# A change to a kernel

A Trainium2 kernel in Tile. Each change is traced through the code before it is run; then its result is given, and at the end why.

## The inputs

From the reference program:

~~~python
kernel_name = 'mk_conv_preact_d4_conv_nchw128_6a3816'
~~~

The reference program's inputs, by name, type and shape:

~~~text
x: float32 [8, 128, 96, 96]
L0_conv_dw_w: float32 [128, 1, 3, 3]
L0_conv_dw_b: float32 [128]
L0_conv_gn_w: float32 [128]
L0_conv_gn_b: float32 [128]
L0_conv_om_w: float32 [216, 128]
L0_conv_om_b: float32 [216]
L1_conv_kernel: float32 [128, 128, 3, 3]
L2_conv_weight: float32 [128, 1, 3, 3]
L2_conv_alpha_x: float32 []
L2_conv_alpha_w: float32 []
L3_conv_kernel: float32 [128, 9, 1, 128]
L3_conv_bias: float32 [128]
~~~

## The kernel

This version passes the check below. Parts that the changes do not touch are left out, as marked.

~~~python
import bisect
import heapq
from contextlib import ExitStack
from types import SimpleNamespace
import concourse.bass as bass
import concourse.tile as tile
from concourse import mybir
from concourse._compat import with_exitstack
from concourse.bass import ds
F32 = mybir.dt.float32
I32 = mybir.dt.int32
AF = mybir.ActivationFunctionType
ALU = mybir.AluOpType
AX = mybir.AxisListType
PSUM = bass.MemoryType.PSUM
DRAM = bass.MemoryType.DRAM
P = 128
NG = 8
GC = P // NG
K2 = 9
GK = NG * K2
RS = 2
NR = 3
RB = 4
CB = 2
CR = RB * CB
TAPS1 = (((3, 4), 7),)
TAPS2 = (((2, 2), 12), ((2, 2), 11))
SIGN_AT, SG, MINUS, TAP, QTAP = -34, 1.55, 3.95, 0.93, 0.82
POOL_AT, MERGE_AT, ACC_AT, LAST_AT = -15, 20, 10, 10
PE_AT, PE_PACE = 10, 3.2
DVE_AT, DVE_PACE = -40, 0.8
L1_AT, L1_PACE = -4, 5.0
SUM_AT = 2
STATS_AT = 59
KEEP12 = 14.0
LAG12 = 4
LG = 4
GN_EPS = 1e-5
# ... lines 40 to 46 stand in the diff
X1_AT, OM_STEP, SLOT_AT = -140, 4.0, 35
BEHIND, AHEAD, CONV_BEHIND = 40, 60, 40
HOLD, BEHIND1 = False, 40
GATE, SLOTS_FROM = 12, 0
LAST_ON_POOL, EACH_ON_POOL, POOL_W = (4, 7, 10, 13, 16, 19, 22), (16,), 20
PAIR, FROM_CHUNK = 1, 6
STATS_ON_ACT, STATS_LATE = True, 0
class Buf:
    def __init__(self, pool):
        self.pool, self.tile, self.left = pool, None, 0
class Pool:
    def __init__(self, tiles, in_order):
        self.tiles, self.free, self.in_order = tiles, list(range(len(tiles))), in_order
        self.made, self.given = 0, 0
class Plan:
    HOP = 0.06
    LATE = ("DVE", "POOL")
    SWITCH, KEEP = 0.1, 0.0
    def __init__(self):
        self.pools, self.tasks = {}, []
    def pool(self, name, tiles, in_order=True):
        self.pools[name] = Pool(tiles, in_order)
    def buf(self, name):
        b = Buf(self.pools[name])
        b.number = b.pool.made
        b.pool.made += 1
        return b
    def task(self, engine, cost, fn, deps, prio, uses=(), lag=0.05, shape=None, gap=0.0, first=-1e9, move=0.0):
        t = SimpleNamespace(engine=engine, cost=cost, fn=fn, prio=prio, uses=list(uses), lag=lag, after=[], shape=shape, gap=gap, first=first, move=move)
        t.number, t.wait = len(self.tasks), len(deps)
        for d in deps:
            d.after.append(t)
        for b in t.uses:
            b.left += 1
        self.tasks.append(t)
        return t
    def takes(self, t):
        need = {}
        for b in t.uses:
            if b.tile is None:
                n = need[b.pool] = need.get(b.pool, 0) + 1
# ... lines 88 to 90 left out
    def order(self):
        ready, busy, shape, events, done = {}, {}, {}, [], []
# ... lines 93 to 104 left out
        while True:
            started = True
            while started:
                started = False
                for e, q in ready.items():
# ... lines 110 to 112 left out
                    for k, (prio, _, t) in enumerate(q):
                        if pick is not None and prio > q[pick][0] + self.KEEP:
                            break
                        same = t.shape is None or t.shape == shape.get(e)
# ... lines 117 to 124 left out
                    if t.shape is not None:
                        cost += self.SWITCH if t.shape != shape.get(e) else 0.0
                        shape[e] = t.shape
# ... lines 128 to 192 left out
):
    nc = tc.nc
    N, _, H, W = x.shape
    HW = H * W
    NCH = H // CR
    FB = RB * W
    FC = CR * W
    KT = k3.shape[1]
    PAD3 = KT // 2
    assert H % CR == 0 and FB <= 512
    NB, HC = 2, P // 2
    YB, BR = 16, H // 16
    NQ, QC = 4, P // 4
    def half(j):
        return slice(j * HC, (j + 1) * HC)
    def quarter(j):
        return slice(j * QC, (j + 1) * QC)
# ... lines 210 to 212 left out
    def put_off(to, ap):
        def load():
            with nc.allow_non_contiguous_dma(reason="a few values per partition"):
                nc.sync.dma_start(to, ap)
        late.append(load)
    def load_const(ap, shape, name):
        t = const.tile(shape, F32, name=name)
# ... lines 220 to 223 left out
    idr = const.tile([P, QC], F32, name="idr")
# ... lines 225 to 227 left out
    for r in range(NQ):
        soon.append(lambda r=r: nc.scalar.dma_start(idr[quarter(r), :], c_ident[:QC, :QC]))
        put_off(
            gm4[quarter(r), :].rearrange("c (b k) -> c b k", k=QC), c_gmean[:QC, :QC].unsqueeze(1).to_broadcast([QC, NQ, QC])
        )
    for j in range(NB):
        for b in range(2):
            soon.append(lambda j=j, b=b: nc.scalar.dma_start(
                gmq[quarter(2 * j + b), half(j)].rearrange("c (e k) -> c e k", k=QC),
                c_gmean[:QC, :QC].unsqueeze(1).to_broadcast([QC, 2, QC]),
            ))
    amean = load_const(c_amean, [P, P], "amean")
    w2s = load_const(w2, [P, K2], "w2s")
# ... lines 241 to 245 left out
    dww = load_const(dw_w, [P, K2], "dww")
# ... lines 247 to 254 left out
    def norm_coefs(pool, psum, stats, mean_of, sc, bi, weight=None, bias=None):
# ... lines 256 to 288 left out
    def bank_view(ap):
        return ap[:, :, :FB].rearrange("p b (r w) -> p b r w", w=W)
# ... lines 291 to 294 left out
    def diagonals(pool, weights, name):
        dg = pool.tile([P, K2, P], F32, name=name)
        for t in range(K2):
            nc.vector.tensor_scalar(dg[:, t, :], ident[:], weights[:, t : t + 1], None, ALU.mult)
        return dg
    def layer0_image(x_img, xn, x1, dwd, pool, psum):
# ... lines 301 to 314 left out
        for c in range(NCH):
            ps = psum.tile([P, CB, 512], F32, name="ps_dw", tag="pm")
            for b in range(CB):
                r = c * CR + b * RB
                for t in range(K2):
                    r0, c0 = RS - 1 + r + t // 3, RS - 1 + t % 3
                    nc.tensor.matmul(
                        ps[:, b, :FB],
# ... lines 323 to 325 left out
                        stop=(t == K2 - 1),
                    )
            cols = x1[:, c * FC : (c + 1) * FC]
            nc.scalar.activation(
                cols.rearrange("p (b f) -> p b f", f=FB), ps[:, :, :FB], AF.Identity, bias=dwb[:]
            )
            for b in range(CB):
                nc.vector.bn_stats(st1[:, c * CB + b, :], x1[:, c * FC + b * FB : c * FC + (b + 1) * FB])
# ... lines 334 to 341 left out
    HB = H // NB
    RP = 1
    XR, XW = HB + 2 * RP, W + 2 * RS
    NST = HB // RB
    NF, NQ = 4, 4
    GR = 3 * K2
    HM = NG * GR // 2
    NS = 2 * RS + 1
    flag = const.tile([1, 1], I32, name="flag")
    xmean = const.tile([P, N], F32, name="xmean")
    with ExitStack() as ph:
# ... lines 353 to 357 left out
        xnd = dram.tile([N, BR, YB + 1, P, XW], F32, name="xnd")
        tmp = wp.tile([P, 6, W], F32, name="tmp")
        flat_tmp = tmp[:].rearrange("p k w -> p (k w)")
        dwq, dwp = (
            flat_tmp[:, 4 * P + k * NB * K2 : 4 * P + (k + 1) * NB * K2].rearrange("p (j t) -> p j t", j=NB) for k in range(2)
        )
        dwbq = wp.tile([P, 2], F32, name="dwbq")
        for a in range(2):
            for e in range(2):
                soon.append(lambda a=a, e=e: nc.scalar.dma_start(
                    dwq[quarter(2 * a + e), :, :], dw_w.rearrange("(j h c) t -> h c j t", h=2, c=QC)[a]
                ))
                put_off(dwbq[quarter(2 * a + e), :], dw_b.rearrange("(j h c) o -> j c (h o)", h=2, c=QC)[a])
        gq = flat_tmp[:, 2 * P : 4 * P].rearrange("p (j c) -> p j c", j=NB)
        for a in range(2):
            for e in range(2):
                put_off(gq[quarter(2 * a + e), :, :], c_gmean.rearrange("(j h c) k -> h c j k", h=2, c=QC)[a])
        junk = wp.tile([P, NB, FB], F32, name="junk")
        zero = flat_tmp[:, : RS * XW]
        nc.gpsimd.memset(zero, 0.0)
        dwn = wp.tile([P, NB, 3, 2, QC], F32, name="dwn")
        dwo = wp.tile([P, NB, 3, QC], F32, name="dwo")
        xq = wp.tile([P, XR, NB, XW], F32, name="xq")
        nc.gpsimd.memset(xq[:, :RP, :, :], 0.0)
        nc.gpsimd.memset(xq[:, XR - RP :, :, :], 0.0)
        nc.gpsimd.memset(xq[:, RP : XR - RP, :, :RS], 0.0)
        nc.gpsimd.memset(xq[:, RP : XR - RP, :, RS + W :], 0.0)
        ysum = wp.tile([P, N, 3, BR], F32, name="ysum")
        yq = wp.tile([P, 3], F32, name="yq")
        beyond = wp.tile([P, 2 * N * BR], F32, name="beyond")
        nc.vector.memset(beyond[:], 0.0)
        omg = wp.tile([P, NG * GR], F32, name="omg")
        ombc = wp.tile([P, 2], F32, name="ombc")
        one = wp.tile([1, 1], F32, name="one")
        nc.vector.memset(one[:], 1.0)
        gp8 = wp.tile([P, NG], F32, name="gp8")
        gc8 = wp.tile([P, NB, NG], F32, name="gc8")
        maskf = wp.tile([P, NF], F32, name="maskf")
        Lx = wp.tile([P, NB, YB, NG], F32, name="Lx")
        LyT = wp.tile([P, P], F32, name="LyT")
        sdds = [wp.tile([P, NF, 32], F32, name=f"sdd{k}") for k in range(2)]
        rvs = wp.tile([P, NB, NF], F32, name="rvs")
        sdp = wp.tile([P, NF], F32, name="sdp")
        plan = Plan()
# ... lines 402 to 409 stand in the diff
            pool = pp if psum else wp
            tiles = [pool.tile(shape, F32, name=f"{'ps_' if psum else ''}{name}{k}") for k in range(n)]
            plan.pool(name, tiles, in_order=in_order)
            if name == "y":
                spare = tiles[0][:].rearrange("p q f -> p (q f)")[:, : 6 * W].rearrange("p (k w) -> p k w", w=W)
            if name == "wx":
                bias_in, bias_by_g = (tiles[1][0:1, 0, j].rearrange("p s w -> p (s w)")[:, : 3 * GK] for j in range(2))
                put_off(bias_in, om_b.rearrange("k r -> (k r)").unsqueeze(0))
        def load_rows(i, lo, hi, on=nc.sync, hs=range(2)):
            for h in hs:
                for p in range(2):
                    for j in range(NB):
                        on.dma_start(
                            xq[quarter(2 * h + p), RP + lo : RP + hi, j, RS : RS + W],
                            x[i, j * HC + h * QC : j * HC + (h + 1) * QC, 2 * lo + p : 2 * hi : 2, :],
                        )
        free_rows, first_om = {}, []
        smalls = []
        for i in range(2):
            smalls.append({
                name: wp.tile([P, n], F32, name=f"{name}{i}")
                for name, n in (
                    ("st", NB * NST * 6), ("mv", 2 * NB), ("mean", NB), ("d", NB), ("sd", NB), ("sc", NB), ("bi", NB),
                    ("st1", 3 * NST), ("mv1", 2), ("d1", 8), ("mean1", 1), ("v1", 1), ("sd1", 1), ("scp", 1), ("bip", 1),
                )
            })
        maps = []
        def make_maps(at):
            v = nc.vector
            by_g = lambda t: t.rearrange("p (g c) -> p g c", g=NG)
            def masks():
                v.tensor_reduce(gp8[:], by_g(gmean[:]), AX.X, ALU.add)
                v.tensor_reduce(gc8[:], gq.rearrange("p j (g c) -> p j g c", g=NG), AX.X, ALU.add)
                v.tensor_reduce(
# ... lines 444 to 456 left out
            def places():
                for f in range(NF):
                    v.tensor_scalar(
                        gq[:, 0, f * 32 : (f + 1) * 32].rearrange("p (y g) -> p y g", g=NG),
                        gp8[:].unsqueeze(1).to_broadcast([P, NQ, NG]), maskf[:, f : f + 1], None, ALU.mult,
# ... lines 462 to 466 left out
            t = plan.task(
                "PE", 0.4, lambda: nc.tensor.transpose(b1.tile[:, 0, :P], gq[:, 0, :], ident[:]), [t], at, uses=[b1], lag=0.2,
# ... lines 469 to 476 left out
            t = plan.task("PE", 0.4, bias_rows, [first], at, uses=[b], lag=0.2)
            maps.append(plan.task("DVE", 0.2, lambda: v.tensor_copy(ombc[:HM, :], b.tile[:HM, 0, 0:2]), [t], at, uses=[b]))
        def paced(behind):
            def task(engine, cost, fn, deps, prio, **more):
                return plan.task(engine, cost, fn, deps, prio + behind, **more)
            return task
        def image(i, at, before=()):
# ... lines 484 to 487 left out
            for m in range(0, NST, step):
                rows = (m * RB, (m + step) * RB)
                deps = [t for k in range(m - 1, m + step + 1) for t in free_rows.get((i - 1, k), [])] + list(before)
                when = at + LOAD_AT + 3 * m
                if i:
                    deps += first_om if i == 1 and m >= GATE else []
                    loads += [[task("SP", 5.0, lambda r=rows: load_rows(i, *r), deps, when, lag=0.6, move=3.4)]] * step
# ... lines 495 to 511 left out
            def start_off():
                nc.scalar.activation(off[:, 0], sums[:, 0, :, 0], AF.Identity, scale=-1.0 / (2 * FB))
            prev = []
            for m in range(NST // 2 if on_act else 0):
                for k in range(2):
                    for j in range(NB):
                        t = task(
                            "ACT", 1.12, lambda k=k, m=m, j=j: total_of(k, m, j), loads[2 * m] + prev,
                            at + LOAD_AT + 8 + 6 * m + STATS_LATE,
                        )
                        stats.append(t)
                    if m == k == 0:
                        prev = [task("ACT", 0.25, start_off, stats, at + LOAD_AT + 8 + STATS_LATE)]
            for m in range(0 if on_act else NST):
                for j in range(NB):
                    stats.append(task(
# ... lines 528 to 531 left out
                        loads[m], at + LOAD_AT + 8 + 3 * m,
# ... lines 533 to 535 left out
            def aggr():
                if on_act:
                    n = 1.0 / (NST * FB)
# ... lines 539 to 563 left out
            t = plan.task(
                "PE", 0.7, lambda: means(b1.tile), [t, *ready], -1e6, uses=[b1], lag=0.1,
# ... lines 566 to 568 left out
            t = plan.task(
                "PE", 0.4, lambda: nc.tensor.matmul(b2.tile[:, 0, 0:NB], gmq[:], d[:], start=True, stop=True),
# ... lines 571 to 591 left out
            when = at + NORM_AT + 40
            t = plan.task("ACT", 0.5, spread, [coefs, *maps, *placed[-1:]] + residuals.get(i - 2, []), when)
            b5 = plan.buf("w")
            t = plan.task("PE", 0.5, lambda: to_places(b5.tile), [t], when, uses=[b5], lag=0.2)
            placed.append(plan.task("ACT", 1.2, lambda: diagonal(b5.tile), [t], when, uses=[b5]))
# ... lines 597 to 601 left out
            for k, a in enumerate(todo):
                norms.append(task(
                    "ACT", 0.7, lambda a=a: norm(*a), [coefs], at + NORM_AT + 1.5 * k
# ... lines 605 to 613 left out
            for e in range(BR):
                t = task("SP", 4.0, lambda e=e: copy_rows(e), norms, at + (COPY_AT if i else COPY_LATE) + 5 * e, lag=2.2, move=3.9, **({} if i else {"first": COPY_FROM + 4 * e}))
                copied.setdefault(i, []).append(t)
            for k in range(NST):
                free_rows[i, k] = list(copied[i])
            st1 = small["st1"][:].rearrange("p (k c) -> p k c", k=3)
            outs, stats1 = [], []
            for c in range(NST):
                ps = plan.buf("s" if i == 0 and c % 2 else "w")
                need = (norms[: NB * (c + 2)] if c < NST - 1 else norms) + (ready if i == 0 else [])
                prev = []
                def near(t, ps=ps, c=c):
                    r0, c0 = RP + c * RB, RS - 1 + t
                    for j in range(NB):
                        for h in range(2):
                            nc.tensor.matmul(
                                ps.tile[half(j), h, :FB],
                                dwn[half(h), j, t].rearrange("p e c -> p (e c)"),
                                xq[half(h), r0 : r0 + RB, j, c0 : c0 + W],
                                start=(t == 0),
                                stop=False,
                            )
                def over(t, ps=ps, c=c):
                    c0 = RS - 1 + t
                    for j in range(NB):
                        for p in range(2):
                            r0 = RP + c * RB + 1 - 2 * p
                            for h in range(2):
                                of = quarter(2 * h + p)
                                nc.tensor.matmul(
                                    ps.tile[quarter(2 * j + 1 - p), h, :FB],
                                    dwo[of, j, t],
                                    xq[of, r0 : r0 + RB, j, c0 : c0 + W],
                                    start=False,
# ... lines 648 to 658 stand in the diff
                        free_rows[i, k] = free_rows[i, k] + prev
                x1 = plan.buf("x1")
                def evict(c=c, x1=x1, ps=ps):
                    for h in range(2):
                        nc.scalar.activation(
                            x1.tile[:, h, :], ps.tile[:, h, :FB], AF.Identity, accum_out=st1[:, h, c : c + 1]
                        )
                ev = plan.task("ACT", 1.5, evict, prev, when + 16 - AHEAD, uses=[ps, x1])
                stats1.append(plan.task(
                    "ACT", 0.97,
                    lambda c=c, x1=x1: nc.scalar.activation(
                        junk[:], x1.tile[:], AF.Square, accum_out=st1[:, 2, c : c + 1]
                    ),
                    [ev], when + 18, uses=[x1],
                ))
                def store(c=c, x1=x1):
                    for j in range(NB):
                        for p in range(2):
                            nc.sync.dma_start(
                                x1d[i, j, p].rearrange("(h c) k w -> c h (k w)", h=2)[:, :, c * FB : (c + 1) * FB],
                                x1.tile[quarter(2 * j + p), :, :],
                            )
                outs.append(plan.task("SP", 2.4, store, [ev], when + 18, uses=[x1], lag=2.2, move=1.3))
            mv1, mean1, v1, sd1, scp, bip = (small[k] for k in ("mv1", "mean1", "v1", "sd1", "scp", "bip"))
            d1, mb, sq = (small["d1"][:, a:b] for a, b in ((0, 3), (3, 5), (5, 8)))
            n1 = NST * FB
            def aggr1():
                nc.vector.tensor_reduce(d1, st1, AX.X, ALU.add)
                nc.vector.scalar_tensor_tensor(mb, d1[:, 0:2], 1.0 / n1, dwbq[:], ALU.mult, ALU.add)
            def spread1():
                nc.scalar.activation(sq[:, 0:2], d1[:, 0:2], AF.Square, scale=1.0 / n1, accum_out=sq[:, 2:3])
                nc.scalar.activation(mv1[:, 0:1], d1[:, 2:3], AF.Identity, scale=1.0 / n1)
                nc.scalar.activation(mv1[:, 1:2], sq[:, 2:3], AF.Identity, bias=mv1[:, 0:1], scale=-1.0)
            def sum1(ps):
# ... lines 693 to 706 left out
            when = -1e6
            g = plan.task("DVE", 0.3, aggr1, [*stats1, *constants], when)
            t = plan.task("ACT", 0.7, spread1, [g], when, lag=0.1)
            b3 = plan.buf("w")
            u = plan.task("PE", 0.5, lambda: sum1(b3.tile), [g, *constants], when, uses=[b3])
            t = plan.task("DVE", 0.5, lambda: mid1(b3.tile), [t, u], when, uses=[b3])
            b4 = plan.buf("w")
            t = plan.task(
                "PE", 0.4, lambda: nc.tensor.matmul(b4.tile[:, 0, 0:1], amean[:], v1[:], start=True, stop=True),
                [t], when, uses=[b4],
            )
            t = plan.task(
                "ACT", 1.6, lambda: nc.scalar.activation(sd1[:], b4.tile[:, 0, 0:1], AF.Sqrt, bias=eps[:], scale=0.5),
                [t], when, uses=[b4],
            )
            t = plan.task("DVE", 0.8, lambda: end1(b4.tile), [t], when, uses=[b4])
            slots = {}
            for j in range(BR + 2 * RS):
                slots[j] = plan.buf("xs")
                first = max(j - 2 * RS, 0)
                need = copied[i] + zeros[i]
                when = CH * (i * BR + first) + SHIFT * (j - first) - SLOT_AT
                slots[j].load = task(
# ... lines 730 to 734 left out
                    need, when, uses=[slots[j]], lag=0.6, move=2.4,
                )
            return outs, t, scp, bip, slots
        def chunk(i, dy, made):
            outs, coefs1, scp, bip, slots = made
            n = i * BR + dy
            at = CH * n
# ... lines 742 to 751 left out
            om = plan.buf("om")
            kept = []
            for m in range(2):
                oe = plan.buf("oe")
                evs = []
                for h in range(2):
                    ps = plan.buf("w")
                    def project(ps=ps, m=m, h=h):
                        rows = x1.tile[:].rearrange("p y w -> p (y w)")
                        for b in range(CB):
                            f0 = (h * CB + b) * FB
                            nc.tensor.matmul(
                                ps.tile[:HM, b, :FB], omg[:, m * HM : (m + 1) * HM], rows[:, f0 : f0 + FB], start=True, stop=True
                            )
                    when = at + X1_AT + 9 + OM_STEP * (2 * m + h)
                    t = task("PE", 1.35, project, [ge, *maps], when, uses=[ps, x1], lag=0.5, shape=P)
                    evs.append(plan.task(
                        "ACT", 0.95,
                        lambda ps=ps, oe=oe, m=m, h=h: nc.scalar.activation(
                            oe.tile[:HM].rearrange("p y w -> p (y w)")[:, h * FC : (h + 1) * FC].rearrange("p (b f) -> p b f", b=CB),
                            ps.tile[:HM, :, :FB], AF.Identity, bias=ombc[:HM, m : m + 1],
                        ),
                        [t], when + 2 - AHEAD, uses=[ps, oe],
# ... lines 775 to 780 left out
            moved = [plan.task(
                "SP", 0.6,
                lambda: nc.sync.dma_start(
                    om.tile[:].rearrange("p a k w -> p (a k w)"),
                    omd[n].rearrange("y (g k) w -> (y g) (k w)", g=NG),
                ),
                kept, at + X1_AT + 25, uses=[om], lag=0.6, move=4.6,
            )]
            if n == 0:
                first_om[:] = moved
                for j in range(SLOTS_FROM, BR + 2 * RS):
                    moved[0].after.append(slots[j].load)
                    slots[j].load.wait += 1
            wx = plan.buf("wx")
            cols = lambda ap: ap.rearrange("p k w -> p (k w)")
            tent = {}
            for a, name in ((1, "ty"), (0, "tx")):
                t0, tm, tp = (plan.buf(name) for _ in range(3))
                tent[a] = {0: t0, -1: tm, 1: tp}
                offs = lambda a=a: om.tile[:, a]
                fns = (
                    (lambda o=offs, t=t0: nc.scalar.activation(t.tile[:], o(), AF.Abs), [t0, om]),
# ... lines 803 to 809 left out
                    (lambda o=offs, t=tm: nc.scalar.activation(t.tile[:], o(), AF.Relu, scale=-1.0), [tm, om]),
                    (lambda o=offs, t=tp: nc.scalar.activation(t.tile[:], o(), AF.Relu), [tp, om]),
                )
                prev = []
                for k, (fn, uses) in enumerate(fns):
                    prev = [plan.task("ACT", 1.2 if k == 1 else 0.98, fn, moved + prev, at + X1_AT + 33 + 6 * (1 - a) + k, uses=uses)]
                    tent[a, k] = prev[0]
# ... lines 817 to 821 left out
            def build(where, size, fn, uses, deps=()):
                on, engine, per, over, scratch = where
                steps[0] += 1
                return [plan.task(
                    engine, over + per * size, lambda: fn(on, scratch), list(deps), at + X1_AT + 36 + steps[0], uses=uses, lag=0.1,
                )]
            on_pool = (nc.gpsimd, "POOL", 2.14e-3 * W, 0.19, tmp[:])
            on_dve = (nc.vector, "DVE", 1.1e-3 * W, 0.1, spare)
            def shift(where, d, t):
                ty, v = tent[1][d], d + 1
                t = build(
                    where, K2, lambda on, s: on.tensor_tensor(ty.tile[:], ty.tile[:], om.tile[:, 2], ALU.mult), [ty, om],
                    [tent[1, step[d]], *t],
                )
                tx = tent[0][0]
                t = build(
                    where, K2,
                    lambda on, s: on.tensor_tensor(
                        flat(wx.tile[:, v, :, 1 : NS - 1]), flat(grid(tx)), flat(grid(ty)), ALU.mult
                    ),
                    [tx, ty, wx], [tent[0, 2], *t],
                )
                for e, end_k, end_s, ks, ss in ((-1, 0, 0, 1, 1), (1, 2, NS - 1, 0, 2)):
                    te = tent[0][e]
                    t = build(
                        where, 3,
                        lambda on, s, te=te, end_k=end_k, end_s=end_s: on.tensor_tensor(
                            wx.tile[:, v, :, end_s], grid(te)[:, :, end_k], grid(ty)[:, :, end_k], ALU.mult
                        ),
                        [te, ty, wx], [tent[0, step[e]], *t],
                    )
                    def inner(on, scratch, te=te, ks=ks, ss=ss):
                        part = scratch.rearrange("p (y x) w -> p y (x w)", y=3)
                        on.tensor_tensor(part, flat(grid(te)[:, :, ks : ks + 2]), flat(grid(ty)[:, :, ks : ks + 2]), ALU.mult)
                        to = flat(wx.tile[:, v, :, ss : ss + 2])
                        on.tensor_tensor(to, to, part, ALU.add)
                    t = build(where, 12, inner, [te, ty, wx], t)
                return t
            def fold(where, to, of, first, deps):
                def add(on, scratch):
                    rows = lambda d, a: wx.tile[:, d, a : a + 2].rearrange("p y x w -> p (y x w)")
                    on.tensor_tensor(rows(1, to), rows(1, to), rows(first, of), ALU.add)
                return build(where, 2 * NS, add, [wx], deps)
# ... lines 865 to 870 left out
            known = (up, upper, lower, lower, lower)
            total = plan.buf("s")
            adds = []
            def add_all(weights, of, first, last):
                for r in range(NQ):
                    for f in range(NF):
                        rows32 = slice(32 * r, 32 * r + 32)
                        nc.tensor.matmul(
                            total.tile[32 * f : 32 * f + 32, r, :FB], weights(rows32, f), of(rows32, f), start=first, stop=last
# ... lines 880 to 882 left out
            adds.append(plan.task(
                "PE", 0.83,
# ... lines 885 to 889 left out
                [mid.load, placed[i]], at, uses=[total, mid], lag=0.5, shape=32,
# ... lines 891 to 894 left out
            for sy in range(NS):
                wb = plan.buf("wb")
                d, y = places[sy]
                cp = plan.task(
                    "ACT", 0.62,
                    lambda wb=wb, d=d, y=y: nc.scalar.activation(
                        wb.tile[:, : NS * W], wx.tile[:, d, y].rearrange("p x w -> p (x w)"), AF.Identity
                    ),
                    known[sy], at + SHIFT * (sy - 1) - AHEAD, uses=[wb, wx], lag=0.1,
                )
                slot = slots[dy + sy]
                last_chunk = n == N * BR - 1
                on_pool_k = LAST_ON_POOL if last_chunk else EACH_ON_POOL if n >= FROM_CHUNK else ()
                sx = 0
                while sx < NS:
                    shared = k in on_pool_k
                    m = PAIR if not shared and sx + PAIR <= NS and not any(k + e in on_pool_k for e in range(PAIR)) else 1
                    pr = plan.buf(("oe" if last_chunk else "oe") if shared else "pr")
                    when = at + SHIFT * sy + SHIFT / NS * sx
                    def mul(wb=wb, pr=pr, slot=slot, sx=sx, m=m):
                        rows = slot.tile[:, :, sx : sx + W]
                        parts, *free = rows.ap
                        nc.vector.tensor_tensor(
                            pr.tile[:, :m],
                            wb.tile[:, sx * W : (sx + m) * W].rearrange("p (s w) -> p s w", s=m).unsqueeze(2).to_broadcast([P, m, GC, W]),
                            bass.AP(rows.tensor, rows.offset, [parts, [1, m], *free]),
                            ALU.mult,
                        ) if m > 1 else nc.vector.tensor_tensor(
                            pr.tile[:, 0],
                            wb.tile[:, sx * W : (sx + 1) * W].unsqueeze(1).to_broadcast([P, GC, W]),
                            rows,
                            ALU.mult,
                        )
                    def mul_pool(pr=pr, slot=slot, sx=sx, d=d, y=y):
                        nc.gpsimd.tensor_tensor(
                            pr.tile[:],
                            wx.tile[:, d, y, sx].unsqueeze(1).to_broadcast([P, GC, W]),
                            slot.tile[:, :, sx : sx + W],
# ... lines 933 to 939 stand in the diff
                        k += 1
                        adds.append(plan.task(
                            "PE", 0.82,
                            lambda pr=pr, last=(k == NS * NS), e=e, shared=shared: add_all(
                                lambda rows32, f: idr[rows32, :],
                                lambda rows32, f: (pr.tile if shared else pr.tile[:, e])[rows32, 4 * f : 4 * f + 4, :],
                                False, last,
                            ),
                            [t, adds[-1]], when + SHIFT / NS * e + 2, uses=[pr, total], lag=0.5, shape=32,
                        ))
                    sx += m
            y = plan.buf("y")
            ev = plan.task(
                "ACT", 1.5,
                lambda: nc.scalar.activation(
                    y.tile[:], total.tile[:, :, :FB], AF.Identity, accum_out=ysum[:, i, 0, dy : dy + 1]
                ),
                [adds[-1]], at + CH - AHEAD, uses=[total, y],
            )
            for h in range(2):
                squares.setdefault(i, []).append(plan.task(
                    "ACT", 0.95,
                    lambda h=h: nc.scalar.activation(
                        junk[:], y.tile[:, 2 * h : 2 * h + 2, :], AF.Square, accum_out=ysum[:, i, 1 + h, dy : dy + 1]
                    ),
                    [ev], at + CH + 6, uses=[y],
                ))
            for f in range(NF):
                def store(f=f):
                    to = y1[i, dy].rearrange("y p w -> (y p) w").rearrange("(r l f c) w -> f l r (c w)", r=NQ, l=32, f=NF)
                    nc.sync.dma_start(to[f], y.tile[32 * f : 32 * f + 32])
                plan.task("SP", 0.6, store, [ev], at + CH + 3, uses=[y], lag=2.2, move=0.65)
            return lower
        neg1 = wp.tile([P, 1], F32, name="neg1")
        nc.vector.memset(neg1[:], -1.0)
        def y_stats(i, at):
# ... lines 976 to 986 left out
            t = plan.task(
                "PE", 0.4, lambda: nc.tensor.matmul(b.tile[:, 0, 0:2], LyT[:], yq[:, 0:2], start=True, stop=True), [t], at,
# ... lines 989 to 1004 left out
        ready = [plan.task("ACT", 0.55 * len(soon), lambda: [load() for load in soon], [], -1e6, lag=3.0)]
        ready = [plan.task("DVE", 3.6, prepare, ready, -1e6)]
        constants = [plan.task("SP", 0.6, load, [], CH * -BR - 29, lag=3.0) for load in late]
        zeros = {}
        for i in range(N):
            zeros[i] = [
                plan.task(
                    "SP", 0.6,
                    lambda i=i, d=d, y=y: nc.sync.dma_start(
                        xnd[i, d : d + RS, y].rearrange("d c w -> c d w"), zero.rearrange("p (d w) -> p d w", w=XW)
                    ),
                    [], CH * (i - 1) * BR - 28, lag=2.2, move=0.45,
# ... lines 1017 to 1019 left out
        make_maps(CH * -BR + 20)
        made = {0: image(0, -CH * BR)}
        for i in range(N):
            for dy in range(BR):
                loaded = chunk(i, dy, made[i])
                if dy == 0 and i + 1 < N:
                    made[i + 1] = image(i + 1, CH * BR * i, [] if i or not HOLD else loaded)
            y_stats(i, CH * BR * (i + 1) + 20)
# ... lines 1028 to 1034 left out
        t = plan.task("PE", 0.4, lambda: nc.tensor.transpose(pt.tile[:1, 0, :P], m1[:], ident[:]), [t], -1e6, uses=[pt], lag=0.1)
# ... lines 1036 to 1039 left out
    with tc.If(far > 0), ExitStack() as ph:
# ... lines 1041 to 1043 left out
        pg = ph.enter_context(tc.tile_pool(name="pg", bufs=2, space=PSUM))
        TH, TW = H + 3, W + 3
        Q = 4 * GC
# ... lines 1047 to 1068 left out
        with tc.For_i(0, N) as i:
# ... lines 1070 to 1084 left out
            with tc.For_i(0, BR) as d:
                nc.vector.tensor_copy(ycur[:], yfirst[:])
                nc.vector.tensor_scalar(yfirst[:], yfirst[:], 1.0, None, ALU.add)
                with tc.For_i(0, YB) as y:
                    xr = gs.tile([P, W], F32, name="xr")
                    nc.sync.dma_start(xr[:], x1d[:].rearrange("(y d) c w -> y d c w", d=BR)[ds(y, 1), ds(d, 1)].rearrange("o p c w -> (o p c) w"))
                    om = pg.tile([P, CB, 512], F32, name="om", tag="pm")
                    nc.tensor.matmul(om[:W, 0, : 3 * GK], xr[:], omw[:], start=True, stop=True)
                    loc = gs.tile([W, 3, GK], F32, name="loc")
                    nc.vector.tensor_tensor(
                        loc[:], om[:W, 0, : 3 * GK].rearrange("p (j k) -> p j k", j=3), ombr[:], ALU.add
# ... lines 1096 to 1120 left out
                    for q in range(4):
                        wy = (fr if q // 2 else fo)[:, 1, :]
                        wx = (fr if q % 2 else fo)[:, 0, :]
                        nc.vector.tensor_tensor(wq[:, :, q], wy, wx, ALU.mult)
# ... lines 1125 to 1134 left out
                    nc.vector.tensor_tensor(
                        gv,
                        gv,
                        wq[:].rearrange("p k q -> p (k q)").unsqueeze(2).to_broadcast([W, GK * 4, GC]),
# ... lines 1139 to 1155 left out
        for i in range(N):
            st = gs.tile([P, NCH * CB, 6], F32, name="st")
            for c in range(NCH):
# ... lines 1159 to 1163 left out
                for b in range(CB):
                    nc.vector.bn_stats(st[:, c * CB + b, :], yr[:, b * FB : (b + 1) * FB])
# ... lines 1166 to 1177 left out
    with ExitStack() as ph:
        wx = ph.enter_context(tc.tile_pool(name="wx", bufs=1))
# ... lines 1180 to 1182 left out
        plan = Plan()
        plan.KEEP = KEEP12
        NP1 = CR // 2
        NP2 = NCH // 2
        PR, NS = 2 * CR, 2
        plan.pool("pq", [pp.tile([P, NQ, 512], F32, name="pq_C")])
        plan.pool("pd", [pp.tile([P, CB, 512], F32, name="pd_C")])
        plan.pool("v", [pv.tile([P, 2, 256], F32, name=f"pv_C{k}") for k in range(2)], in_order=False)
        for name, n, shape in (
            ("yw", 3, [P, CR + 2, W + 2]), ("d", 2, [P, 4, NP1, W + 2]),
            ("sg", 1, [P, PR + 2, W]), ("th", 1, [P, PR + 2, W]), ("xq", 2, [P, PR + 2, W + 2]),
            ("ac", 2, [P, CB, FB]), ("q", 2, [P, FB]), ("o", 2, [P, NQ, FB]), ("pt", 8, [P, CB, FB]),
        ):
            pool = wx if name in ("yw", "d", "sg", "th") else wp
            tiles = [pool.tile(shape, F32, name=f"{name}C{k}") for k in range(n)]
# ... lines 1198 to 1208 left out
        wsg = wp.tile([P, K2], F32, name="wsg")
        wth = wp.tile([P, K2], F32, name="wth")
        dgs = [wp.tile([P, K2, QC], F32, name=name) for name in ("dgv", "dgx")]
        def tap_weights(at, before):
# ... lines 1213 to 1221 left out
            def quarter_mean():
                nc.vector.tensor_scalar(gm4[:], gm4[:], 1.0 / NQ, None, ALU.mult)
            plan.task("DVE", 0.3, quarter_mean, before, at)
            s = plan.task("DVE", 0.4, both, [s], at)
            return [s] + [
                plan.task("DVE", 0.16, lambda a=(dg, w, t): diagonal(*a), [s], at)
                for dg, w in zip(dgs, (wsg, w2s)) for t in range(K2)
# ... lines 1229 to 1263 left out
        def centre(i, coefs, deps, prio):
# ... lines 1265 to 1270 left out
            centres[i] = [
                plan.task(
                    "POOL", 0.45, lambda k=k, op=op: nc.gpsimd.tensor_tensor(to[:, k - 1, :], km1[:, k, 1, :], sdi[:], op),
# ... lines 1274 to 1277 left out
        smalls = [
            {
                name: wp.tile([P, n], F32, name=f"{name}C{i}")
                for name, n in (
                    ("st2", NCH * CB * 6), ("st3", NQ * NP2 * 6), ("wc", 1),
                    *((f"{a}_{b}", 1) for a in ("mean", "v", "sd", "sc", "bi") for b in "yv"), ("mv_v", 2),
                    ("mv_o", 2 * NQ), ("d_o", NQ), ("mean_o", 1), ("sd_o", 1),
# ... lines 1285 to 1288 left out
        CENTER = K2 // 2
        all_taps = [(0, t) for t in range(K2) if t != CENTER] + [(1, t) for t in range(K2)]
# ... lines 1291 to 1295 left out
        def edge(tile_, c, last):
            if c == 0:
                nc.gpsimd.memset(tile_[:, 0, :], 0.0)
            if c == last:
                n = tile_.shape[1]
                nc.gpsimd.memset(tile_[:, n - 1, :], 0.0)
        uncentred = {}
        def group_coefs(i, kind, mv, deps, prio):
# ... lines 1304 to 1309 left out
            t = plan.task(
                "PE", 0.4, lambda: nc.tensor.matmul(b1.tile[:, 0, 0:1], gmean[:], mv[:, 0:1], start=True, stop=True),
# ... lines 1312 to 1316 left out
            t = plan.task(
                "PE", 0.4, lambda: nc.tensor.matmul(b2.tile[:, 0, 0:1], gmean[:], v[:], start=True, stop=True),
# ... lines 1319 to 1332 left out
        def y_coefs(i, prio, before=()):
            return group_coefs(i, "y", ymv[:, i, :], list(before), prio)
        def conv_chunk(i, c, coefs, at, before):
# ... lines 1336 to 1340 left out
            def load():
# ... lines 1342 to 1349 left out
            t = plan.task("SP", 1.3, load, [], at - 60, uses=[yw], lag=3.0)
            if c in (0, NCH - 1):
                t = plan.task("POOL", 0.2, lambda: edge(yw.tile[:], c, NCH - 1), [t], at - 20, uses=[yw])
# ... lines 1353 to 1359 left out
            for k, a, b, op in ((1, 1, 2, ALU.add), (0, 0, 2, ALU.subtract), (3, 1, 3, ALU.subtract), (2, 2, 1, ALU.subtract)):
                made[k] = plan.task(
                    "POOL", 0.92,
# ... lines 1363 to 1370 left out
            flat = lambda ps: ps.tile[:].rearrange("p a b -> p (a b)")[:, :FB]
# ... lines 1372 to 1377 left out
            for m, k in enumerate((1, 0, 3, 2)):
                ms[k] = plan.buf("v")
                last = [plan.task(
                    "PE", 2.05, lambda ps=ms[k], k=k: products(ps, k), [made[k], weights1[-1], *centres[i]] + last,
                    at + L1_PACE * m, uses=[ms[k], d], lag=0.4,
                    shape=P,
# ... lines 1384 to 1430 left out
        def tap_pair(i, p, norms, at, n_pools, n_pe):
# ... lines 1432 to 1437 left out
            near = norms[max(2 * p - 1, 0) : 2 * p + 3]
            later = at + 20
            readers = [
                plan.task("ACT", SG, lambda: nc.scalar.activation(sg.tile[:, :n, :], v, AF.Sign), near, at + SIGN_AT, uses=[sg]),
                plan.task(
                    "ACT", SG + 0.05, lambda: nc.scalar.activation(th.tile[:, :n, :], v, AF.Tanh, scale=alx[:]), near,
# ... lines 1444 to 1446 left out
            t = plan.task(
                "POOL", MINUS,
# ... lines 1449 to 1456 left out
            signs = plan.task("POOL", MINUS, plus, [t], at + SIGN_AT + 5, uses=[sg, th, xq])
# ... lines 1458 to 1462 left out
            def tap_pe(src, t, first):
                for j in range(NQ):
                    for b in range(NQ):
                        t_, rows, cols = rows_from(src, t, b * RB, RB)
                        nc.tensor.matmul(
                            pq.tile[quarter(b), j, :FB], dgs[src][quarter(j), t, :], t_[quarter(j), rows, cols],
                            start=first, stop=False,
                        )
            def merge(parts, last):
                for j in range(NQ):
                    for b in range(NQ):
                        nc.tensor.matmul(
                            pq.tile[quarter(b), j, :FB], idr[quarter(j), :], parts[b // CB].tile[quarter(j), b % CB, :],
# ... lines 1476 to 1486 left out
            def on_pool(h, at, taps):
                parts, sums = [], []
                for k, (_, t) in enumerate(taps):
                    pt = plan.buf("pt")
                    done = plan.task(
# ... lines 1492 to 1495 left out
                        near, at + POOL_AT + k, uses=[pt],
                    )
                    readers.append(done)
                    if k:
                        done = plan.task(
                            "POOL", 1.8,
# ... lines 1502 to 1507 left out
            def on_dve(h, at, taps):
                pd = plan.buf("pd")
                last = plan.task(
                    "ACT", 0.8,
                    lambda: nc.scalar.activation(bank_view(pd.tile), rows8(0, CENTER, h), AF.Identity, scale=s["wc"][:]),
                    near, at + DVE_AT - 2, uses=[pd], lag=0.1,
                )
                readers.append(last)
                for k, (src, t) in enumerate(taps):
                    last = plan.task(
                        "DVE", TAP, lambda src=src, t=t: tap_dve(src, t, h, pd),
                        near + ([signs] if src else []) + [last], at + DVE_AT + DVE_PACE * k, uses=[pd] + ([xq] if src else []),
# ... lines 1520 to 1524 left out
                t = plan.task(
                    "ACT", 0.8,
                    lambda: nc.scalar.activation(ac.tile[:], pd.tile[:, :, :FB], AF.Identity, bias=s["mean_v"][:]),
# ... lines 1528 to 1536 left out
            prev = []
            for k, (src, t) in enumerate(pe_taps):
                prev = [plan.task(
                    "PE", QTAP, lambda src=src, t=t, k=k: tap_pe(src, t, k == 0),
                    near + ([signs] if src else []) + prev, at + PE_AT + PE_PACE * k, uses=[pq] + ([xq] if src else []), lag=0.3,
                    shape=QC,
                )]
                if not src:
                    readers += prev
                if k == 0:
                    first = prev
            added = plan.task(
                "PE", QTAP, lambda: merge([a for a, _ in sums], False), first + [t for _, ts in sums for t in ts],
                at + MERGE_AT, uses=[pq] + [a for a, _ in sums], lag=0.3, shape=QC,
            )
            t = plan.task(
                "PE", QTAP, lambda: merge([a for a, _ in dves], True), [t for _, t in dves] + prev + [added], later + LAST_AT,
                uses=[pq] + [a for a, _ in dves], lag=0.3, shape=QC,
            )
            o = plan.buf("o")
            t = plan.task(
                "ACT", 1.5, lambda: nc.scalar.activation(o.tile[:], pq.tile[:, :, :FB], AF.Identity), [t], later + LAST_AT,
                uses=[pq, o],
            )
            def store():
                for b in range(NQ):
                    f0 = (p * NQ + b) * FB
                    nc.sync.dma_start(
                        x3[i].rearrange("(j c) f -> c j f", c=QC)[:, :, f0 : f0 + FB], o.tile[quarter(b), :, :]
                    )
            plan.task("SP", 2.4, store, [t], later + LAST_AT, uses=[o], lag=2.5)
            st = s["st3"][:].rearrange("p (j c k) -> p j c k", j=NQ, k=6)
            stats = [
# ... lines 1570 to 1572 left out
                for j in range(NQ)
            ]
            return readers + [dves[0][1], dves[1][1]], stats
        def out_coefs(i, stats, at):
            s = smalls[i % 2]
            mv, d, mean, sd = s["mv_o"][:].rearrange("p (j k) -> p j k", k=2), s["d_o"], s["mean_o"], s["sd_o"]
            st = s["st3"][:].rearrange("p (j f) -> p j f", j=NQ)
            def aggr():
                for j in range(NQ):
# ... lines 1582 to 1584 left out
            def means(ps):
                nc.tensor.matmul(ps[:, 0, 0:NQ], gm4[:], mv[:, :, 0], start=True, stop=True)
                for j in range(NQ):
                    nc.tensor.matmul(ps[quarter(j), 1, 0:1], gm4[:, quarter(0)], mv[:, j, 0:1], start=True, stop=True)
            def mid(ps):
                nc.vector.tensor_copy(mean[:], ps[:, 1, 0:1])
                for j in range(NQ):
                    add_square(d[:, j : j + 1], ps, j, mv[:, j, 0:1], mv[:, j, 1:2])
            def variances(ps):
                for j in range(NQ):
# ... lines 1595 to 1602 left out
            t = plan.task("PE", 0.7, lambda: means(b1.tile), [t], at, uses=[b1])
            t = plan.task("DVE", 0.7, lambda: mid(b1.tile), [t], at, uses=[b1])
            b2 = plan.buf("v")
            t = plan.task("PE", 0.5, lambda: variances(b2.tile), [t], at, uses=[b2])
# ... lines 1607 to 1649 left out
    with ExitStack() as ph:
        wx = ph.enter_context(tc.tile_pool(name="wxD", bufs=1))
        size = [P, N, LG, W]
        xts, xgs = [wx.tile(size, F32, name="xtD0")], [wx.tile(size, F32, name="xgD0")]
# ... lines 1654 to 1658 left out
        for h, (a, b) in enumerate(halves):
            rows_in.append(wx.tile([P, b - a, WR], F32, name=f"row{h}"))
            nc.vector.memset(rows_in[h][:], 0.0)
            trs.append([wx.tile([P, 2, b - a, VR], F32, name=f"tr{k}_{h}") for k in range(3)])
# ... lines 1663 to 1671 left out
        def pair(h):
            pa, pb, m2 = state[h]
            nf = m2.shape[1]
# ... lines 1675 to 1698 left out
        def load(g, queue=nc.sync):
# ... lines 1700 to 1712 left out
        with tc.manual_schedule():
            load(0, nc.gpsimd)
            load(1)
            for i in range(N):
                norm(0, i)
            for n, (g, r, h) in enumerate(order + [(None, 0, h) for h in range(len(halves))]):
# ... lines 1719 to 1760 left out
                if k == 0 and g > 0 and g + 1 < H // LG:
                    load(g + 1)
# ... lines 1763 to 1770 left out
):
    import numpy as np
    def by_kind(a):
        a = np.asarray(a)[: NG * K2 * 3].reshape(NG, K2 * 3, -1)
        kinds = (a[:, 0 : 2 * K2 : 2], a[:, 1 : 2 * K2 : 2], a[:, 2 * K2 :])
        return np.stack([k.reshape(GK, -1) for k in kinds])
    _, _, H, W = x.shape
    f = np.float32
    gk = np.arange(GK)
    px, py = (gk % 3 - 1).astype(f), (gk % K2 // 3 - 1).astype(f)
    res = np.arange(NR)
    sx, sy = (p[:, None] + (res - p[:, None] + 1) % NR - 1 for p in (px, py))
    ch = np.arange(P)
    sel = np.zeros((P, len(shift_places()), P), f)
    for n, (y, x_) in enumerate(shift_places()):
        reach = (abs(py - y) <= 1) & (abs(px - x_) <= 1)
        sel[:GK, n] = (gk[:, None] // K2 == ch[None, :] // GC) & reach[:, None]
    first = (gk // K2) * (H + 3) * (W + 3) + 2 * (W + 3) + 2
    return {
        "x": x,
        "dw_w": np.asarray(L0_conv_dw_w).reshape(P, K2),
# ... lines 1792 to 1796 left out
        "k1": np.asarray(L1_conv_kernel).transpose(1, 2, 3, 0).reshape(P, K2, P),
        "w2": np.asarray(L2_conv_weight).reshape(P, K2),
# ... lines 1799 to 1806 left out
        "c_shift": np.concatenate([px[:, None] - sx, py[:, None] - sy], 1).astype(f),
# ... lines 1808 to 1810 left out
def kernel(**inputs):
# ... lines 1812 to 1816 left out
    for name, a in _arrays(**inputs).items():
        a = np.ascontiguousarray(a)
        arrays[f"in_{name}"] = a
        args.append(nc.dram_tensor(f"in_{name}", a.shape, mybir.dt.from_np(a.dtype), kind="ExternalInput").ap())
    args.append(nc.dram_tensor("out_0", inputs["x"].shape, F32, kind="ExternalOutput").ap())
# ... lines 1822 to 1825 left out
~~~

## The check

Each version is built for the chip and then run in the instruction-level simulator with its race detector on. The run must end, and the outputs must be finite and agree with the reference within bounds. A version can fail by a data race, a semaphore race, a deadlock, NaN or inf, wrong values, a read of memory that it has not written, or a refusal by the build. The simulator fills memory that was never written with NaN and refuses most reads of bytes that still belong to an earlier tile. Tile gives a tile its slot at its first write; tiles of one tag take their slots in the order in which the code first writes them, while other ready work may be reordered; a deadlock over slots is found when the kernel is built.

## Change 1, to the kernel above

~~~diff
--- before.py
+++ after.py
@@ -40,7 +40,7 @@
 def shift_places():
     every = [(sy, sx) for sy in range(-RS, RS + 1) for sx in range(-RS, RS + 1)]
     return sorted(every, key=lambda s: (s[0] % NR, s[1] % NR))
-CONV_COST = 0.66, 0.8
+CONV_COST = 1.98, 0.65
 CH, SHIFT, PE_KEEP = 47.0, 8.6, 2.0
 LOAD_AT, NORM_AT, COPY_AT, COPY_LATE, COPY_FROM = -140, -90, -20, 220, 52
 CONV_AT, CONV_STEP, CONV_PACE = -60, 20, 1.5
@@ -402,8 +402,8 @@
         plan.SWITCH, plan.KEEP = 0.2, PE_KEEP
         for name, n, shape, psum, in_order in (
             ("s", 1, [P, NQ, 512], True, True), ("wb", 2, [P, 512], True, True), ("w", 1, [P, CB, 512], True, False),
-            ("xs", 5, [P, GC, XW], False, True), ("pr", 3, [P, 1, GC, W], False, True), ("y", 1, [P, NQ, FB], False, True),
-            ("om", 1, [P, 3, K2, W], False, True), ("ty", 4, [P, K2, W], False, True), ("tx", 4, [P, K2, W], False, True),
+            ("xs", 5, [P, GC, XW], False, True), ("pr", 4, [P, 1, GC, W], False, True), ("y", 1, [P, NQ, FB], False, True),
+            ("om", 1, [P, 3, K2, W], False, True), ("ty", 3, [P, K2, W], False, True), ("tx", 3, [P, K2, W], False, True),
             ("wx", 2, [P, 3, 3, NS, W], False, True), ("x1", 2, [P, NB, FB], False, False),
             ("x1c", 1, [P, YB, W], False, True), ("oe", 2, [P, YB, W], False, False),
         ):
@@ -648,11 +648,11 @@
                                     stop=(t == 2),
                                 )
                 when = at + CONV_AT + CONV_STEP * c
-                for k in range(6):
+                for k in range(4):
                     prev = [task(
-                        "PE", CONV_COST[k // 3], lambda t=k % 3, tap=(near, over)[k // 3]: tap(t), need + prev,
+                        "PE", CONV_COST[min(k, 1)], lambda k=k: over(k - 1) if k else [near(t) for t in range(3)], need + prev,
                         when + CONV_PACE * k + (CONV_BEHIND - BEHIND if i else 0), uses=[ps], lag=0.5,
-                        shape=HC if k < 3 else QC,
+                        shape=QC if k else HC,
                     )]
                 for k in (c - 1, c, c + 1):
                     if (i, k) in free_rows:
@@ -933,7 +933,7 @@
                             ALU.mult,
                         )
                     if shared:
-                        t = plan.task("POOL", 3.65, mul_pool, [*known[sy], slot.load], when - POOL_W, uses=[wx, pr, slot], lag=0.1)
+                        t = plan.task("POOL", 2.95, mul_pool, [*known[sy], slot.load], when - POOL_W, uses=[wx, pr, slot], lag=0.1)
                     else:
                         t = plan.task("DVE", 0.06 + 1.66 * m, mul, [cp, slot.load], when, uses=[wb, pr, slot], lag=0.1)
                     for e in range(m):
~~~

### Trace

1. The diff, hunk by hunk.
   - `CONV_COST` becomes `1.98, 0.65`. These are planner costs only.
   - Pool `pr` goes from 3 to 4 tiles of `[P, 1, GC, W]`. Pools `ty` and `tx` go from 4 to 3 tiles of `[P, K2, W]`, all in SBUF.
   - The conv loop of `image` goes from six PE tasks per block to four. The first runs all three `near` taps and the next three run `over(0..2)`. They write the PSUM buffer `ps` (pool "s" or "w") and read `xq`, `dwn` and `dwo`.
   - The `mul_pool` cost goes from 3.65 to 2.95, again planner only.

2. Costs. `cost` enters `plan.task` as a number for ordering. Data dependencies travel through `deps`, and Tile adds the semaphores from the accesses in the emitted order. The two cost edits can change the order but do not themselves remove a dependency.

3. Space. `wb` is `[P, 512]` and is sliced as `: NS * W`, so 5W ≤ 512. `dwq` and `dwp` need 4·128 + 2·18 = 548 columns of `tmp`, so 6W ≥ 548. W therefore lies from 92 to 102. With W = 96, one more `pr` tile adds 16·96·4 = 6144 bytes. Two fewer tent tiles remove 2·9·96·4 = 6912 bytes. The sum falls by 768 bytes, so there is no overflow.

4. Does three tent tiles per axis deadlock the planner? A chunk takes `t0, tm, tp = (plan.buf(name) for _ in range(3))`, exactly three per name, and both pools are `in_order=True`. On the first chunk, buffers 0, 1 and 2 take the three tiles. Chunk 1's buffer 3 waits until one is released. Chunk 0 needs no fourth, so its `shift` steps can finish and release. A middle chunk and the last chunk are alike. No cycle shows in the printed lines. A fourth `pr` tile only loosens the wait.

5. New task shapes. Task k = 0 has shape HC, since `near` writes `ps.tile[half(j), h, :FB]` with 64 output partitions. Tasks 1 to 3 have shape QC, which matches `over`. `start=(t == 0)` occurs in `near(0)` and `stop=(t == 2)` in `over(2)`, so the order near 0, 1, 2, then over 0, 1, 2 is the old order. The chain through `need + prev` keeps it: each task waits for its predecessor. The tap sequence for one block, taken alone, is right.

6. Which `near` and `over` does the new lambda call? The removed line bound the function when the task was made: `lambda t=k % 3, tap=(near, over)[k // 3]: tap(t)`. The added line is `lambda k=k: over(k - 1) if k else [near(t) for t in range(3)]`. Only `k` is bound by default. `near` and `over` are free names, looked up in the frame of `image` when the lambda runs. Both are redefined on every trip of `for c in range(NST)`, as `def near(t, ps=ps, c=c)`.

7. When does the lambda run? `plan.task` stores `fn=fn` and appends the task; nothing in it calls `fn`. A lambda can run only after `image` has finished its `c` loop, because planning takes place after the tasks are recorded. By then the cells hold the definitions of the last trip. The call that runs the stored functions is left out. It may stand inside `order` or after it.

8. By hand for image 0, taking H = W, so H = 96, HB = 48 and NST = 12. The buffer is `plan.buf("s" if i == 0 and c % 2 else "w")`.
   - c = 0: the task lists `uses=[ps]` with a "w" buffer, but it calls the `near` of c = 11. That one writes the "s" buffer of c = 11 and reads rows from RP + 44.
   - c = 6: again "w" is held, and "s" is written with the rows of block 11.
   - c = 11: "s" is held and written, which is the only block done as intended.

   For image 1 every block uses "w", a pool of one tile. The physical tile is then the expected one, but all twelve blocks hold the rows of block 11.

9. What does `evict` for c = 0 read? It has proper defaults, `def evict(c=c, x1=x1, ps=ps)`, and reads `ps.tile[:, h, :FB]` for h = 0 and 1 of the "w" tile, 384 columns in each of two banks. Who wrote those columns? The printed earlier users of "w" write little: `b2.tile[:, 0, 0:NB]` is two columns of bank 0, and the bias rows are read from `b.tile[:HM, 0, 0:2]`. The wide `project` writes use "w" too, but they need stored blocks of x1 and come after these evictions. So bank 1 of "w" is essentially unwritten at the first eviction. In this path no other engine fills it.

10. Consequence. The PSUM fill there is NaN. `evict` copies it to `x1.tile` and also sums it into `st1[:, h, 0]` through `accum_out`. `aggr1` reduces `st1`, so the group statistics, `scp`, `bip` and every later value of image 0 are NaN. If an even block came out finite, it would still hold wrong values.

11. Does another failure come sooner? Tile orders accesses by the tiles really touched, so the PE write of "s" and the ACT read of "w" do not form an unordered pair. The Trainium skill's PSUM page says an opening matmul clears bits over its bank and quadrants. Blocks c and c + 1 now share "s" and may interleave, which on the chip spoils sums but raises no error. If the omitted code ran `fn` while planning, the tile of c = 11 could still be None and Python would stop. The printed `order` gathers a list `done`, which leaves that open.

12. Weighing. The space and tent-pool edits close. The late-bound `near` and `over` are certain on every schedule: image 0's even blocks are evicted from a bank no conv matmul wrote. The read of unwritten PSUM would first show as NaN on its way through the statistics. A report of the unwritten read itself is the near alternative, and plain wrong values rank below. The forecast is a failure by NaN.

Verdict before the run: it produces NaN or inf (chance of passing: 3 in 100).

### Result

The version read memory that it had not written, or went out of bounds.

~~~text
RuntimeError: Attempt to read data for psum tensor ps_w0_126 (id: 4) accessed memory that's partially uninitialized
~~~

## Why change 1 failed

Another version passed the same check. Against the failing version:

~~~diff
--- before.py
+++ after.py
@@ -41,14 +41,14 @@
     every = [(sy, sx) for sy in range(-RS, RS + 1) for sx in range(-RS, RS + 1)]
     return sorted(every, key=lambda s: (s[0] % NR, s[1] % NR))
 CONV_COST = 1.98, 0.65
-CH, SHIFT, PE_KEEP = 47.0, 8.6, 2.0
-LOAD_AT, NORM_AT, COPY_AT, COPY_LATE, COPY_FROM = -140, -90, -20, 220, 52
-CONV_AT, CONV_STEP, CONV_PACE = -60, 20, 1.5
+CH, SHIFT, PE_KEEP = 47.0, 9.2, 2.0
+LOAD_AT, NORM_AT, COPY_AT, COPY_LATE, COPY_FROM = -200, -90, -50, 220, 52
+CONV_AT, CONV_STEP, CONV_PACE = -160, 20, 1.5
 X1_AT, OM_STEP, SLOT_AT = -140, 4.0, 35
 BEHIND, AHEAD, CONV_BEHIND = 40, 60, 40
 HOLD, BEHIND1 = False, 40
 GATE, SLOTS_FROM = 12, 0
-LAST_ON_POOL, EACH_ON_POOL, POOL_W = (4, 7, 10, 13, 16, 19, 22), (16,), 20
+LAST_ON_POOL, EACH_ON_POOL, POOL_W = (4, 7, 10, 13, 16, 19, 22), (19,), 20
 PAIR, FROM_CHUNK = 1, 6
 STATS_ON_ACT, STATS_LATE = True, 0
 class Buf:
@@ -650,7 +650,7 @@
                 when = at + CONV_AT + CONV_STEP * c
                 for k in range(4):
                     prev = [task(
-                        "PE", CONV_COST[min(k, 1)], lambda k=k: over(k - 1) if k else [near(t) for t in range(3)], need + prev,
+                        "PE", CONV_COST[min(k, 1)], lambda k=k, near=near, over=over: over(k - 1) if k else [near(t) for t in range(3)], need + prev,
                         when + CONV_PACE * k + (CONV_BEHIND - BEHIND if i else 0), uses=[ps], lag=0.5,
                         shape=QC if k else HC,
                     )]
~~~

The rule comes from the code. Python looks up free names when a lambda runs, and `plan.task` only stores `fn`. The added lambda binds only `k`, so all stored conv tasks call the `near` and `over` of the last `c`. Their own defaults, `ps=ps, c=c`, then select the last block's rows and buffer.

In image 0 that buffer is "s", because the last `c` is odd: `YB, BR = 16, H // 16` implies that 16 divides H, so NST = H/8 is even. Even blocks therefore list a "w" buffer in `uses`, while their matmuls write "s". `evict`, bound correctly, reads `ps.tile[:, h, :FB]` of "w" over 128 partitions and two banks, where none of that block's conv matmuls landed; at most the products of earlier users of "w", several of them in left-out lines, may be there. That fits "partially uninitialized" on `ps_w0_126`. The message does not name the reader; the first even block's `evict` is likely.

In the repair, `near=near, over=over` binds each block's own functions. This cures the fault; the other changed constants set priorities and choose which product goes to Pool, and do not alter which functions the conv tasks call. The original kernel was protected by `tap=(near, over)[k // 3]`.

The results on a chip would be wrong too: `evict` would pass whatever PSUM held into x1 and the statistics, since the Trainium skill's PSUM page says nothing resets its data between executes of one process. Blocks would also be computed from the last block's rows.

The trace in hindsight. The cause was right and the read of unwritten memory was named only as "the near alternative"; the run did not show NaN. Steps 6 to 9 decided it.

False: step 12, "would first show as NaN on its way through the statistics". The checker refused the read of `ps_w0_126` itself, so step 10's NaN in `st1`, `scp` and `bip` was not reached.

Step 8's H = 96 and NST = 12 were assumed; only the even NST matters. Step 9's "essentially unwritten" rested partly on left-out lines, such as the body of `to_places` and the pools of `b1` and `b2`, and it passed over the 128-column transpose into `b1`; the message confirms only that part of what was read was unwritten. Step 11's doubt about an early `fn` call is settled: a simulator read was reached, with no failure on a missing tile. Its interleaving in "s" is not shown by the run; in the passing version neighbouring blocks of image 0 use "w" and "s" in turn. Step 4's three tent tiles pass there.

To carry over. When a deferred lambda in a loop is rewritten, check that every function redefined on each trip is bound as a default; defaults inside that function do not help if the function's own name is looked up late.
